# A change to a kernel

A Trainium2 kernel in raw Bass. Each change is traced through the code before it is run; then its result is given, and at the end why.

## The inputs

The reference program's inputs, by name, type and shape:

~~~text
L0_attn_x: float32 [16, 512, 128]
L0_attn_w_q: float32 [128, 128]
L0_attn_w_k: float32 [128, 32]
L0_attn_w_v: float32 [128, 32]
L0_attn_w_o: float32 [128, 128]
L0_ffn_Wr: float32 [8, 128]
L0_ffn_br: float32 [8]
L0_ffn_W1: float32 [8, 512, 128]
L0_ffn_b1: float32 [8, 512]
L0_ffn_W2: float32 [8, 128, 512]
L0_ffn_b2: float32 [8, 128]
L0_ffn_gamma: float32 [128]
L0_ffn_beta: float32 [128]
~~~

## The kernel

This version passes the check below. Parts that the changes do not touch are left out, as marked.

~~~python
import numpy as np
import concourse.bass as bass
from concourse import mybir
from contextlib import ExitStack
BATCH, SEQ, D = 16, 512, 128
HEADS, KV, HD = 16, 4, 8
REP = HEADS // KV
E, F = 8, 512
P = 128
T = SEQ // P
FC = F // P
QK = (HEADS + KV) * HD
QKV = QK + KV * HD
CAP, EPS, THETA = 50.0, 1e-5, 10000.0
TERMS = 8
ROWS = TERMS * HD
SLOT = 1024
MASKS = 5
DW = D + 2
SLOTS = 5
TILES = BATCH * T
PICKS = 2
HALVES = 2
HB = BATCH // HALVES
HT = HB * T
NT = HT * PICKS + E - 1
NSLOT = HALVES * NT
LAG, H_LAG = 4, 2
STEPS = BATCH * KV
X_RING, O_RING = 9, 4
LEAD = X_RING // 2
W_RING, B_RING = 4, 8
X_LOADS = 4
PICK_RING = 3
W_LOADS = 10
MISC_RING = 2
T_RING = 3
ZERO_ROWS, ZERO_DMAS = 9, 8
assert ZERO_ROWS * ZERO_DMAS >= NT
NEWTON = 11
FIRST_SLOT_STEP, LAST_SLOT_STEP = 12, 55
FIRST_SCATTER, SCATTERS_A_STEP = (3, 19), (8, 6)
COMBINE_AT = {36 + 2 * c: c for c in range(HB)} | {56 + c: HB + c for c in range(HB)}
GROUPS = [range(0, 4), range(4, 8), range(8, 12), range(12, 14), range(14, 16)]
FINISH = {43: [0], 44: [1], 45: [2], 46: [3], 51: [4], 52: [5], 53: [6], 54: [7], 60: [8], 61: [9], 62: [10, 11], 63: [12, 13]}
def opening():
# ... lines 47 to 50 left out
    for k, part in enumerate(rms):
# ... lines 52 to 56 left out
        if k + 2 < HB:
            out += [("x_norm", k + 2)]
    return out + [("k_transpose", 0, 0), ("k_transpose", 0, 1)] + [("q_transpose", 0, t) for t in range(T)]
def router_extras():
    at = {n: [] for n in range(STEPS + KV)}
# ... lines 62 to 73 left out
    at[18] += [("count", 1), ("total", 1), ("rank", 1)]
    return at
def attention_step(b, g):
    def s(k):
        return ("scores", b, g, k)
    return ((("normalise_x", b + 1), s(0), s(1), "slot", ("y_transpose", b - 1, 2), s(2), "slot", ("exp", b, 0, 0),
             ("x_transpose", b + 1), s(3), ("pv", b - 1, 3, 0), "slot", s(4), ("pv", b - 1, 3, 1), "slot", ("exp", b, 0, 1),
             ("qkv", b + 1, 0), ("qkv", b + 1, 1), "slot"),
# ... lines 82 to 90 left out
def make_order():
    out, extras = opening(), router_extras()
    slots_done, scattered = 0, [0, 0]
    for n in range(STEPS + KV):
        b, g = n // KV, n % KV
        step = list(attention_step(b, g))
        span = LAST_SLOT_STEP - FIRST_SLOT_STEP
        want = (NSLOT + LAG) * min(max(n + 1 - FIRST_SLOT_STEP, 0), span) // span
        count = want - slots_done
        places = [i for i, part in enumerate(step) if part == "slot"]
# ... lines 101 to 104 left out
        step = [part for part in step if part != "slot"]
        if not count:
            for u, k in ((0, 1), (1, 4)):
                step.remove(("exp", b, g, u))
# ... lines 109 to 127 left out
        for part in step:
            if part[0] in ATTENTION and not 0 <= part[1] < BATCH:
                continue
            out.append(part)
    assert slots_done == NSLOT + LAG and scattered == [HT * PICKS] * 2
    out += [("finish", c) for c in GROUPS[-1]]
    assert len(set(out)) == len(out)
    return out
ATTENTION = ("normalise_x", "scores", "y_transpose", "exp", "x_transpose", "pv", "qkv", "qk_rms", "y_tok", "split", "out_proj",
             "k_transpose", "q_transpose")
MISC = ("y_transpose", "y_tok", "out_proj", "x_transpose", "qkv", "k_transpose", "q_transpose", "slot", "router_transpose", "router",
        "count", "total", "rank")
ORDER = make_order()
USE = {part: n for n, part in enumerate(part for part in ORDER if part[0] in MISC)}
def diag_slots():
    place = {}
    for pair in range(2):
        first, second = (0, 1) if pair == 0 else (3, 4)
        for a in range(2):
            h = 2 * pair + a
            place[h, 0] = first * SLOT + 512 * a
            place[h, 3] = second * SLOT + 512 * a
            place[h, 1] = second * SLOT + 512 * a + 128
            place[h, 2] = 2 * SLOT + 512 * a + 256 * pair
    return place
PLACE = diag_slots()
def build_program(nc, x, w_q, w_k, w_v, w_o, b1t, w1t, w2t, wrt, br, b2, gamma, beta, rope, out):
# ... lines 155 to 157 left out
    ALU = mybir.AluOpType
    ACT = mybir.ActivationFunctionType
    X = mybir.AxisListType.X
    ctx = ExitStack()
    with ctx:
        def sb(name, shape, dt=f32):
            return ctx.enter_context(nc.sbuf_tensor(name, shape, dt))
        def sem(name):
            return ctx.enter_context(nc.semaphore(name))
        rows_in = [nc.dram_tensor(f"rows_in{h}", [ZERO_DMAS * ZERO_ROWS * P, DW], f32).ap() for h in range(HALVES)]
        rows_out = [nc.dram_tensor(f"rows_out{h}", [PICKS * (HT * P + ZERO_ROWS * P), D], f32).ap() for h in range(HALVES)]
# ... lines 169 to 176 left out
        br_sb = sb("br_sb", [P, E])
        b1_t = [sb(f"b1_t{i}", [P, FC]) for i in range(B_RING)]
        b2_t = [sb(f"b2_t{i}", [P, D]) for i in range(W_RING)]
        gb = sb("gb", [P, 2, D])
# ... lines 181 to 184 left out
        before = sb("before", [P, P], bf16)
# ... lines 186 to 214 left out
        slot_i = sb("slot_i", [P, PICKS, TILES], i32)
        tile_e = sb("tile_e", [P, NSLOT], i32)
        tile_rev = sb("tile_rev", [P, NSLOT])
        xsT = [sb(f"xsT{i}", [P, P]) for i in range(T_RING)]
        hT = [sb(f"hT{i}", [P, F]) for i in range(T_RING)]
        o_row = [sb(f"o_row{i}", [P, D]) for i in range(O_RING)]
        o_idx = [sb(f"o_idx{i}", [P, 1], i32) for i in range(O_RING)]
        xs = [sb(f"xs{i}", [P, DW]) for i in range(X_RING)]
        space = sb("space", [P, 3456])
        def cuts(of=space):
            at = [0]
            def cut(n, dt=f32):
                v = of[:, at[0]:at[0] + n]
                at[0] += n
                assert at[0] <= of.shape[1], at[0]
                return v if dt == f32 else v.bitcast(dt)
            return cut
        cut = cuts()
        lg = cut(HT * E).rearrange("p (t e) -> p t e", e=E)
        both = cut(2 * HT * E)
        lg2 = both[:, 0:HT * E].rearrange("p (t e) -> p t e", e=E)
        r_tmp = both[:, HT * E:2 * HT * E].rearrange("p (t e) -> p t e", e=E)
        rank = both.rearrange("p (e c) -> p e c", e=E)
        oh_b = cut(PICKS * HT * E // 2, bf16).rearrange("p (e c) -> p e c", e=E)
        tot_b = cut(E * P // 2, bf16).rearrange("p (e c) -> p e c", e=E)
        cmp = cut((E - 1) * NT).rearrange("p (e n) -> p e n", e=E - 1)
        tile_f = cut(NT)
        m12 = cut(PICKS * HT).rearrange("p (j t) -> p j t", j=PICKS)
        r_idx = cut(HT)
        gap = cut(HT)
        gap_e = cut(HT)
        slot_f = cut(PICKS * HT).rearrange("p (j t) -> p j t", j=PICKS)
        nt, inc1, inc2, start = (cut(E) for _ in range(4))
        cnt_i = cut(E, i32)
        rxT = [cut(T * P) for _ in range(2)]
        cut = cuts()
        picked = [cut(T * PICKS * D).rearrange("p (t j d) -> p t j d", t=T, j=PICKS) for _ in range(PICK_RING)]
        c_mv = cut(TILES * 2).rearrange("p (t k) -> p t k", k=2)
        c_ve, c_rstd, c_tmp = (cut(TILES) for _ in range(3))
        zero_rows = probs[1][:, 0:ZERO_ROWS * DW]
        ps_score = [ctx.enter_context(nc.psum_tensor(f"ps_score{i}", [P, SLOT], f32)) for i in range(2)]
        ps_y = ctx.enter_context(nc.psum_tensor("ps_y", [P, SEQ], f32))
        ps_hid = ctx.enter_context(nc.psum_tensor("ps_hid", [P, F], f32))
        ps_misc = [ctx.enter_context(nc.psum_tensor(f"ps_misc{i}", [P, 512], f32)) for i in range(MISC_RING)]
        x_loaded = [sem(f"x_loaded{i}") for i in range(X_LOADS)]
        w_loaded, consts_made = sem("w_loaded"), sem("consts_made")
        zeroed, zero_made = [sem(f"zeroed{i}") for i in range(HALVES)], sem("zero_made")
        stat_done, aggr_done, ln_chain = sem("stat_done"), sem("aggr_done"), sem("ln_chain")
        shift_ready, act_xn, dve_xn, router_xn = sem("shift_ready"), sem("act_xn"), sem("dve_xn"), sem("router_xn")
        route, gap_ready, gap_exp, slots_ready = sem("route"), sem("gap_ready"), sem("gap_exp"), sem("slots_ready")
        onehot_ready, tot_ready = sem("onehot_ready"), sem("tot_ready")
        scattered = [sem(f"scattered{i}") for i in range(HALVES)]
        tile_e_ready = sem("tile_e_ready")
        xn_ready = sem("xn_ready")
        misc_full, misc_free = sem("misc_full"), [sem(f"misc_free{i}") for i in range(MISC_RING)]
        qk_ready, sq_ready = sem("qk_ready"), sem("sq_ready")
        ms_ready, rms_chain = sem("ms_ready"), sem("rms_chain")
        qkn_ready, rope_ready, rope_step = sem("qkn_ready"), sem("rope_ready"), sem("rope_step")
        rows_ready, split_ready = sem("rows_ready"), sem("split_ready")
        kq_ready, beta_added = sem("kq_ready"), sem("beta_added")
        score_full, score_free = sem("score_full"), sem("score_free")
        exp_done, mask_done = sem("exp_done"), sem("mask_done")
        pv_done, y_free = sem("pv_done"), sem("y_free")
        den_ready = sem("den_ready")
        xs_loaded = [sem(f"xs_loaded{i}") for i in range(X_RING)]
        w1_loaded = [sem(f"w1_loaded{i}") for i in range(W_RING)]
        w2_loaded = [sem(f"w2_loaded{i}") for i in range(W_RING)]
        hid_full, hid_free = sem("hid_full"), sem("hid_free")
        o_ready = sem("o_ready")
        o_stored = [sem(f"o_stored{i}") for i in range(O_RING)]
        picked_in = [sem(f"picked_in{i}") for i in range(PICK_RING)]
        ids_made = sem("ids_made")
        parted, summed, c_stats, c_mv_ready = sem("parted"), sem("summed"), sem("c_stats"), sem("c_mv_ready")
        c_chain = sem("c_chain")
        fin_chain, combined = sem("fin_chain"), sem("combined")
        out_stored = sem("out_stored")
        def fill(pe, part):
            n = USE[part]
            if n >= MISC_RING:
                pe.wait_ge(misc_free[n % MISC_RING], n // MISC_RING)
            return ps_misc[n % MISC_RING]
        def drain(eng, part):
            n = USE[part]
            eng.wait_ge(misc_full, n + 1)
            return ps_misc[n % MISC_RING], misc_free[n % MISC_RING]
        def freed(part):
            n = USE[part]
            return misc_free[n % MISC_RING], n // MISC_RING + 1
        roots = [part for part in ORDER if part[0] == "root"]
        def root_done(c):
            k = [r[1] <= c < r[2] for r in roots].index(True)
            return (k + 1) * (NEWTON + 1)
        def finished(c):
            return [part[1] for part in ORDER if part[0] == "finish"].index(c) + 1
        block = ctx.enter_context(nc.Block())
        @block.sync
        def _(sp):
            def weights(pairs):
                for dst, src in pairs:
                    sp.dma_start(dst, src).then_inc(w_loaded, 16)
            for b in range(BATCH):
                q = b % X_LOADS
                if b >= X_LOADS:
                    sp.wait_ge(x_loaded[q], 16 * (b // X_LOADS))
                sp.dma_start(x_res[:, b * T * D:(b + 1) * T * D].rearrange("p (t d) -> p t d", t=T),
                             x[b].rearrange("(t p) d -> p t d", p=P)).then_inc(x_loaded[q], 16)
                if b == 0:
                    weights(((w_qkv[:, 0:HEADS * HD], w_q), (w_qkv[:, HEADS * HD:QK], w_k), (w_qkv[:, QK:QKV], w_v)))
                elif b == X_LOADS - 1:
                    weights(((wr_sb[:, :], wrt), (br_sb[:, :], br.rearrange("(o e) -> o e", o=1).broadcast_to([P, E])),
                             (cos2[:, :, :], rope[0].rearrange("(t p) d -> p t d", p=P)),
                             (sin2[:, :, :], rope[1].rearrange("(t p) d -> p t d", p=P)), (w_out[:, :], w_o),
                             (gb[:, 0, :], gamma.rearrange("(o e) -> o e", o=1).broadcast_to([P, D])),
                             (gb[:, 1, :], beta.rearrange("(o e) -> o e", o=1).broadcast_to([P, D]))))
            sp.wait_ge(zero_made, 2)
            span = P * ZERO_ROWS
            for h in range(HALVES):
                for n in range(ZERO_DMAS):
                    sp.dma_start(rows_in[h][n * span:(n + 1) * span, :].rearrange("(p r) d -> p (r d)", r=ZERO_ROWS),
                                 zero_rows).then_inc(zeroed[h], 16)
            def load_rows(n):
                if n % NT == 0:
                    sp.wait_ge(scattered[n // NT], 16 * HT * PICKS)
                sp.dma_start(xs[n % X_RING][:, :], rows_in[n // NT][n % NT * P:(n % NT + 1) * P, :]).then_inc(xs_loaded[n % X_RING], 16)
            def load_w1(n):
                if n % NT == 0:
                    sp.wait_ge(tile_e_ready, 2 * (n // NT + 1))
                if n >= W_RING:
                    sp.wait_ge(hid_full, n - W_RING + 1)
                e = sp.value_load(tile_e[0:1, n:n + 1], min_val=0, max_val=E - 1)
                sp.dma_start(w1_t[n % W_RING][:, :], w1t[:, bass.ds(e * F, F)]).then_inc(w1_loaded[n % W_RING], 16)
                sp.dma_start(b1_t[n % B_RING][:, :], b1t[:, bass.ds(e * FC, FC)]).then_inc(w1_loaded[n % W_RING], 16)
            def load_w2(n):
                e = sp.value_load(tile_e[0:1, n:n + 1], min_val=0, max_val=E - 1)
                sp.dma_start(w2_t[n % W_RING][:, :].rearrange("p (k d) -> p k d", d=D),
                             w2t[:, bass.ds(e * FC, FC), :]).then_inc(w2_loaded[n % W_RING], 16)
                sp.dma_start(b2_t[n % W_RING][:, :], b2[bass.ds(e, 1), :].broadcast_to([P, D])).then_inc(w2_loaded[n % W_RING], 16)
            def slot(s):
                if s == 0:
                    for n in range(LEAD):
                        load_rows(n)
                    load_w1(0)
                if s + LEAD < NSLOT:
                    load_rows(s + LEAD)
                if s + 1 < NSLOT:
                    load_w1(s + 1)
                m = s - LAG
                if m >= 0:
                    sp.wait_ge(o_ready, m + 1)
                if s < NSLOT:
                    load_w2(s)
            def picks(c):
                if c % HB == 0:
                    done = NT * (c // HB + 1)
                    for k in range(O_RING):
                        sp.wait_ge(o_stored[k], 16 * len(range(k, done, O_RING)))
                if c >= PICK_RING:
                    sp.wait_ge(summed, c - PICK_RING + 1)
                rows = PICKS * T * P
                sp.dma_start(picked[c % PICK_RING],
                             rows_out[c // HB][c % HB * rows:(c % HB + 1) * rows, :].rearrange("(t p j) d -> p t j d", p=P, j=PICKS))\
                    .then_inc(picked_in[c % PICK_RING], 16)
            def finish(c):
                sp.wait_ge(combined, finished(c))
                sp.dma_start(out[c].rearrange("(t p) d -> p t d", p=P),
                             u[:, c % HB * T:(c % HB + 1) * T, :]).then_inc(out_stored, 16)
# ... lines 381 to 427 left out
            def scatter(h, n):
                if n == 0:
                    pool.wait_ge(slots_ready, h + 1)
                    pool.wait_ge(zeroed[h], 16 * ZERO_DMAS)
                    pool.wait_ge(router_xn, h + 1)
                    pool.wait_ge(ids_made, 1)
                t, j = h * HT + n // PICKS, n % PICKS
                pool.indirect_dma_start(rows_in[h], bass.IndirectOffsetOnAxis(ap=slot_i[:, j, t:t + 1], axis=0),
                                        xn_half[:, t % HT, :], None).then_inc(scattered[h], 16)
            def slot(s):
                m = s - LAG
                if m >= 0:
                    pool.wait_ge(o_ready, m + 1)
                    pool.indirect_dma_start(rows_out[m // NT], bass.IndirectOffsetOnAxis(ap=o_idx[m % O_RING][:, :], axis=0),
                                            o_row[m % O_RING][:, :], None).then_inc(o_stored[m % O_RING], 16)
            for part, *a in ORDER:
                if part == "exp":
                    mask(*a)
                elif part == "scatter":
                    scatter(*a)
                elif part == "slot":
                    slot(*a)
        @block.scalar
        def _(act):
            def tanh(b, g, k):
                n = b * 4 + g
                if n == 1 and k == 0:
                    for h in range(HALVES):
                        act.wait_ge(zeroed[h], 16 * ZERO_DMAS)
                act.wait_ge(score_full, n * SLOTS + (k + 1))
                if k == 0 and n >= 2:
                    act.wait_ge(pv_done, n - 1)
                nc.scalar.activation(probs[g % 2][:, k * SLOT:(k + 1) * SLOT], ps_score[(SLOTS * g + k) % 2][:, :],
                                     ACT.Tanh, scale=1.0 / (CAP * HD ** 0.5)).then_inc(score_free, 1)
            def exp(b, g, unit):
                k0, k1 = ((0, 2), (2, SLOTS))[unit]
                act.wait_ge(score_free, (b * 4 + g) * SLOTS + k1)
                v = probs[g % 2][:, k0 * SLOT:k1 * SLOT]
                nc.scalar.activation(v, v, ACT.Exp, scale=CAP).then_inc(exp_done, 1)
            def x_norm(c):
                act.wait_ge(shift_ready, [c < r[2] for r in roots].index(True) + 1)
                for t in range(c * T, (c + 1) * T):
                    last = nc.scalar.activation(xn_half[:, t, 0:D], x_res[:, t * D:(t + 1) * D], ACT.Identity,
                                                scale=rstd[:, t:t + 1], bias=shift[:, t:t + 1])
                last.then_inc(act_xn, 1)
            def take_router(part):
                bank, free = drain(act, part)
                nc.scalar.activation(rxT[part[1] % 2], bank[:, :], ACT.Copy).then_inc(free, 1)
            def gap_exponent(h):
                act.wait_ge(gap_ready, h + 1)
                nc.scalar.activation(gap_e, gap, ACT.Exp).then_inc(gap_exp, 1)
            def hidden(s):
                m = s - H_LAG
                if not 0 <= m < NSLOT:
                    return
                act.wait_ge(hid_full, m + 1)
                for c in range(FC):
                    last = nc.scalar.activation(hT[m % T_RING][:, c * P:(c + 1) * P], ps_hid[:, c * P:(c + 1) * P],
                                                ACT.Relu, bias=b1_t[m % B_RING][:, c:c + 1])
                last.then_inc(hid_free, 1)
            for item in ORDER:
                part, *a = item
                if part == "scores":
                    tanh(*a)
                elif part == "exp":
                    exp(*a)
                elif part == "x_norm":
                    if a[0] < HB:
                        x_norm(*a)
                elif part == "router_transpose":
                    if a[0] < HB:
                        take_router(item)
                elif part == "count":
                    gap_exponent(*a)
                elif part == "slot":
                    hidden(*a)
        @block.tensor
        def _(pe):
            pe.wait_ge(consts_made, 12)
            def scores(b, g, k):
                par, n = b % 2, (b * 4 + g) * SLOTS + k
                if g == 0 and k == 0:
                    pe.wait_ge(kq_ready, b + 1)
                if n >= 2:
                    pe.wait_ge(score_free, n - 1)
                dst = ps_score[n % 2]
                for (h, i), at in sorted(PLACE.items(), key=lambda it: (it[1] % 512, it[1])):
                    if at // SLOT != k:
                        continue
                    head = REP * g + h
                    at -= k * SLOT
                    cols = SEQ - P * i
                    rows = slice(ROWS * (head % 2), ROWS * (head % 2) + ROWS)
                    last = nc.tensor.matmul(dst[:, at:at + cols], kT[par][rows, (g - head % 2) % KV, i * P:(i + 1) * P],
                                            qT[par][rows, head // 2, i * P:SEQ], start=(at % 512 == 0), stop=True,
                                            skip_group_check=True)
                last.then_inc(score_full, 1)
            def pv(b, g, half):
                n = b * 4 + g
                if half == 0:
                    pe.wait_ge(mask_done, n * MASKS + MASKS)
                    if n >= 1:
                        pe.wait_ge(y_free, n)
                for i in (0,) if half == 0 else range(1, T):
                    for h in range(REP):
                        at = PLACE[h, i]
                        last = nc.tensor.matmul(ps_y[32 * h:32 * h + 32, i * P:SEQ], v_aug[b % 2][:, i, g, :],
# ... lines 535 to 538 left out
            def four_transposes(bank, part):
                for t in range(T):
                    last = nc.tensor.transpose(bank[:, t * P:(t + 1) * P], part(t), ident[:, :])
                last.then_inc(misc_full, 1)
            def y_transpose(item):
                _, b, g = item
                pe.wait_ge(y_free, b * 4 + (g + 1))
                four_transposes(fill(pe, item), lambda t: y_raw[g % 2][:, t * P:(t + 1) * P])
            def y_tok_transpose(item):
                pe.wait_ge(*freed(("y_transpose", item[1], KV - 1)))
                four_transposes(fill(pe, item), lambda t: y_tok[:, t, :])
            def out_proj(item):
                pe.wait_ge(*freed(("y_tok", item[1])))
                bank = fill(pe, item)
                for t in range(T):
                    last = nc.tensor.matmul(bank[:, t * P:(t + 1) * P], yT[:, t * P:(t + 1) * P], w_out[:, :],
                                            start=(t == 0), stop=True, skip_group_check=True)
                last.then_inc(misc_full, 1)
            def x_transpose(item):
                pe.wait_ge(xn_ready, item[1] * T + T)
                four_transposes(fill(pe, item), lambda t: xn[:, t, :])
            def qkv(item):
                _, b, half = item
                if b == 0:
                    pe.wait_ge(w_loaded, 16 * W_LOADS)
                pe.wait_ge(*freed(("x_transpose", b)))
                bank = fill(pe, item)
                for v in range(2):
                    t = 2 * half + v
                    last = nc.tensor.matmul(bank[:, v * QKV:(v + 1) * QKV], xnT[:, t * P:(t + 1) * P], w_qkv[:, :],
                                            start=(v == 0), stop=True, skip_group_check=True)
                last.then_inc(misc_full, 1)
            def k_transpose(item):
                _, b, which = item
                pe.wait_ge(rows_ready, b * 9 + 9)
                bank = fill(pe, item)[:, :].bitcast(bf16)
                for v in range(2):
                    for t in range(T):
                        at, pair = (v * T + t) * P, 2 * which + v
                        last = nc.tensor.transpose(bank[:, at:at + P],
                                                   k_rows[:, t, pair:pair + 2, :, :].rearrange("p v r d -> p (v r d)"),
                                                   ident_b[:, :])
                last.then_inc(misc_full, 1)
            def q_transpose(item):
                t = item[2]
                bank = fill(pe, item)[:, :].bitcast(bf16)
                for j in range(HEADS // 2):
                    last = nc.tensor.transpose(bank[:, j * P:(j + 1) * P],
                                               q_rows[:, t, 2 * j:2 * j + 2, :, :].rearrange("p h r d -> p (h r d)"),
                                               ident_b[:, :])
                last.then_inc(misc_full, 1)
            def router_transpose(item):
                c = item[1]
                if c < HB:
                    pe.wait_ge(act_xn, c + 1)
                else:
                    pe.wait_ge(dve_xn, (c - HB + 1) * T)
                four_transposes(fill(pe, item), lambda t: xn_half[:, (c * T + t) % HT, 0:D])
            def router(item):
                c = item[1]
                pe.wait_ge(*freed(("router_transpose", c)))
                bank = fill(pe, item)
                for t in range(T):
                    last = nc.tensor.matmul(bank[:, t * E:(t + 1) * E], rxT[c % 2][:, t * P:(t + 1) * P], wr_sb[:, :],
                                            start=(t == 0), stop=True, skip_group_check=True)
                last.then_inc(misc_full, 1)
            def count(item):
                pe.wait_ge(onehot_ready, PICKS * (item[1] + 1))
                bank = fill(pe, item)
                for e in range(E):
                    last = nc.tensor.matmul(bank[0:PICKS * HT, e:e + 1], oh_b[:, e, :], ones_b[:, :], start=(e == 0), stop=True,
                                            skip_group_check=True)
                last.then_inc(misc_full, 1)
            def total(item):
                pe.wait_ge(*freed(("count", item[1])))
                bank = fill(pe, item)
                for e in range(E):
                    last = nc.tensor.matmul(bank[:, e:e + 1], tot_b[0:PICKS * HT, e, :], ones_b[0:PICKS * HT, :], start=(e == 0), stop=True,
                                            skip_group_check=True)
                last.then_inc(misc_full, 1)
            def rank_rows(item):
                bank = fill(pe, item)
                c = PICKS * HT
                nc.tensor.matmul(bank[:, :].rearrange("p (e c) -> p e c", e=E), before[:, :], oh_b[:, :, :],
                                 start=True, stop=False, skip_group_check=True)
                for e in range(E):
                    last = nc.tensor.matmul(bank[:, e * c:(e + 1) * c], tot_b[0:c, e, :], before[0:c, 0:c],
                                            start=False, stop=True, skip_group_check=True)
                last.then_inc(misc_full, 1)
            def slot(item):
                s = item[1]
                bank = fill(pe, item)
                if s < NSLOT:
                    pe.wait_ge(xs_loaded[s % X_RING], 16 * (s // X_RING + 1))
                    last = nc.tensor.transpose(bank[:, 0:P], xs[s % X_RING][:, 0:D], ident[:, :])
                m = s - LAG
                if m >= 0:
                    pe.wait_ge(w2_loaded[m % W_RING], 32 * (m // W_RING + 1))
                    pe.wait_ge(hid_free, m + 1)
                    for c in range(FC):
                        last = nc.tensor.matmul(bank[:, P:2 * P], hT[m % T_RING][:, c * P:(c + 1) * P],
                                                w2_t[m % W_RING][:, c * P:(c + 1) * P], start=(c == 0 and s >= NSLOT),
                                                stop=(c == FC - 1), skip_group_check=True)
                last.then_inc(misc_full, 1)
                m = s - H_LAG
                if 0 <= m < NSLOT:
                    pe.wait_ge(w1_loaded[m % W_RING], 32 * (m // W_RING + 1))
                    pe.wait_ge(*freed(("slot", m)))
                    if m >= 1:
                        pe.wait_ge(hid_free, m)
                    for c in range(FC):
                        last = nc.tensor.matmul(ps_hid[:, c * P:(c + 1) * P], w1_t[m % W_RING][:, c * P:(c + 1) * P],
                                                xsT[m % T_RING][:, :], start=(c == 0), stop=True, skip_group_check=True)
                    last.then_inc(hid_full, 1)
            for item in ORDER:
                part, *a = item
                if part == "scores":
                    scores(*a)
                elif part == "pv":
                    pv(*a)
                elif part == "y_transpose":
                    y_transpose(item)
                elif part == "y_tok":
                    y_tok_transpose(item)
                elif part == "out_proj":
                    out_proj(item)
                elif part == "x_transpose":
                    x_transpose(item)
                elif part == "qkv":
                    qkv(item)
                elif part == "k_transpose":
                    k_transpose(item)
                elif part == "q_transpose":
                    q_transpose(item)
                elif part == "router_transpose":
                    router_transpose(item)
                elif part == "router":
                    router(item)
                elif part == "count":
                    count(item)
                elif part == "total":
                    total(item)
                elif part == "rank":
                    rank_rows(item)
                elif part == "slot":
                    slot(item)
        @block.vector
        def _(dve):
            V = nc.vector
            V.memset(zero_rows, 0.0).then_inc(zero_made, 1)
            def newton(sem_, base, a, y, tmp, parts=(0, 1)):
                def step(n):
                    for k, ins in enumerate((lambda: V.tensor_tensor(tmp, y, y, ALU.mult),
                                             lambda: V.scalar_tensor_tensor(tmp, tmp, -0.5, a, ALU.mult, ALU.mult),
                                             lambda: V.scalar_tensor_tensor(y, tmp, 1.5, y, ALU.add, ALU.mult))):
                        dve.wait_ge(sem_, base + 3 * n + k + 2)
                        ins().then_inc(sem_, 1)
                if 0 in parts:
                    V.tensor_scalar(tmp.bitcast(i32), a.bitcast(i32), 1, None, ALU.logical_shift_right).then_inc(sem_, 1)
                    dve.wait_ge(sem_, base + 1)
                    V.tensor_scalar(y.bitcast(i32), tmp.bitcast(i32), -1.0, float(0x5f3759df), ALU.mult, ALU.add).then_inc(sem_, 1)
                    step(0)
                if 1 in parts:
                    step(1)
                    step(2)
            def row_stats(b):
                dve.wait_ge(x_loaded[b % X_LOADS], 16 * (b // X_LOADS + 1))
                for t in range(T):
                    V.bn_stats(stats[b % 2][:, t, :], x_res[:, (b * T + t) * D:(b * T + t + 1) * D]).then_inc(stat_done, 1)
                dve.wait_ge(stat_done, b * T + T)
                for t in range(T):
                    V.bn_aggr(mv[:, b * T + t, :], stats[b % 2][:, t, :]).then_inc(aggr_done, 1)
            def row_root(item):
                _, b0, b1 = item
                base = roots.index(item) * (NEWTON + 1)
                v = slice(b0 * T, b1 * T)
                dve.wait_ge(aggr_done, b1 * T)
                V.tensor_scalar(ve[:, v], mv[:, v, 1], EPS, None, ALU.add).then_inc(ln_chain, 1)
                dve.wait_ge(ln_chain, base + 1)
                newton(ln_chain, base + 1, ve[:, v], rstd[:, v], nr_tmp[:, v])
                if b1 <= HB:
                    dve.wait_ge(ln_chain, base + 1 + NEWTON)
                    V.scalar_tensor_tensor(shift[:, v], mv[:, v, 0], -1.0, rstd[:, v], ALU.mult, ALU.mult).then_inc(shift_ready, 1)
            def x_norm(c):
                if c == HB:
                    dve.wait_ge(scattered[0], 16 * HT * PICKS)
                dve.wait_ge(ln_chain, root_done(c))
                for t in range(c * T, (c + 1) * T):
                    V.tensor_scalar(xn_half[:, t - HT, 0:D], x_res[:, t * D:(t + 1) * D], mv[:, t:t + 1, 0], rstd[:, t:t + 1],
                                    ALU.subtract, ALU.mult).then_inc(dve_xn, 1)
            def normalise(b):
                dve.wait_ge(ln_chain, root_done(b))
                for t in range(T):
                    V.tensor_scalar(xn[:, t, :], x_res[:, (b * T + t) * D:(b * T + t + 1) * D],
                                    mv[:, b * T + t:b * T + t + 1, 0], rstd[:, b * T + t:b * T + t + 1],
                                    ALU.subtract, ALU.mult).then_inc(xn_ready, 1)
            def take(item, dst):
                bank, free = drain(dve, item)
                V.tensor_copy(dst, bank[:, :]).then_inc(free, 1)
            def take_qkv(item):
                _, b, half = item
                if b == 0:
                    dve.wait_ge(consts_made, 12)
                    dve.wait_ge(w_loaded, 16 * W_LOADS)
                bank, free = drain(dve, item)
                bank = bank[:, 0:2 * QKV].rearrange("p (u c) -> p u c", u=2)
                V.tensor_copy(qk[:, 2 * half:2 * half + 2, :, :].rearrange("p u h d -> p u (h d)"),
                              bank[:, :, 0:QK]).then_inc(qk_ready, 1)
                V.tensor_copy(v_aug[b % 2][:, 2 * half:2 * half + 2, :, 0:HD],
                              bank[:, :, QK:QKV].rearrange("p u (g d) -> p u g d", g=KV)).then_inc(free, 1)
            def qk_square(b):
                dve.wait_ge(qk_ready, 2 * b + 2)
                V.tensor_tensor(qk_a[:, :, :, :], qk[:, :, :, :], qk[:, :, :, :], ALU.mult).then_inc(sq_ready, 1)
                dve.wait_ge(sq_ready, b + 1)
                V.tensor_reduce(ms[:, :], qk_a[:, :, :, :].rearrange("p t h d -> p (t h) d"), X, ALU.add).then_inc(ms_ready, 1)
                dve.wait_ge(ms_ready, 2 * b + 1)
                V.tensor_scalar(ms[:, :], ms[:, :], 1.0 / HD, EPS, ALU.mult, ALU.add).then_inc(ms_ready, 1)
            def qk_root(b, parts):
                dve.wait_ge(ms_ready, 2 * b + 2)
                newton(rms_chain, b * NEWTON, ms[:, :], rms[:, :], rms_tmp[:, :], parts)
            by_head = [P, T, HEADS + KV, HD]
            def qk_scale(b):
                dve.wait_ge(rms_chain, b * NEWTON + NEWTON)
                v = qk[:, :, :, :].rearrange("p t h d -> p (t h) d")
                V.tensor_tensor(v, v, rms[:, :].unsqueeze(2).broadcast_to([P, T * (HEADS + KV), HD]), ALU.mult).then_inc(qkn_ready, 1)
                dve.wait_ge(qkn_ready, b + 1)
                V.tensor_tensor(qk_a[:, :, :, :], qk[:, :, :, :], cos2[:, :, :].unsqueeze(2).broadcast_to(by_head),
                                ALU.mult).then_inc(rope_step, 1)
            def qk_rotate(b):
                for half in range(2):
                    o, s = HD // 2 * half, HD // 2 * (1 - half)
                    V.tensor_tensor(qk_b[:, :, :, o:o + HD // 2], qk[:, :, :, s:s + HD // 2],
                                    sin2[:, :, o:o + HD // 2].unsqueeze(2).broadcast_to([P, T, HEADS + KV, HD // 2]),
                                    ALU.mult).then_inc(rope_step, 1)
                dve.wait_ge(rope_step, 3 * b + 3)
                V.tensor_tensor(qk_a[:, :, :, :], qk_a[:, :, :, :], qk_b[:, :, :, :], ALU.add).then_inc(rope_ready, 1)
            qk_rms = (qk_square, lambda b: qk_root(b, (0,)), lambda b: qk_root(b, (1,)), qk_scale, qk_rotate)
            def split_first(b):
                dve.wait_ge(rope_ready, b + 1)
                V.tensor_copy(parts[0][:, :, :, :], qk_a[:, :, :, :]).then_inc(split_ready, 1)
                dve.wait_ge(split_ready, 4 * b + 1)
                V.tensor_tensor(qk_b[:, :, :, :], qk_a[:, :, :, :], parts[0][:, :, :, :], ALU.subtract).then_inc(split_ready, 1)
            def split_rest(b):
                dve.wait_ge(split_ready, 4 * b + 2)
                V.tensor_copy(parts[1][:, :, :, :], qk_b[:, :, :, :]).then_inc(split_ready, 1)
                dve.wait_ge(split_ready, 4 * b + 3)
                V.tensor_tensor(parts[2][:, :, :, :], qk_b[:, :, :, :], parts[1][:, :, :, :], ALU.subtract).then_inc(split_ready, 1)
# ... lines 786 to 798 left out
            def take_k(item):
                _, b, which = item
                bank, free = drain(dve, item)
                V.tensor_copy(kT[b % 2][:, 2 * which:2 * which + 2, :],
                              bank[:, :].bitcast(bf16).rearrange("p (u c) -> p u c", u=2)).then_inc(free, 1)
            def take_q(item):
                _, b, t = item
                bank, free = drain(dve, item)
                V.tensor_copy(qT[b % 2][:, :, t * P:(t + 1) * P],
                              bank[:, :].bitcast(bf16).rearrange("p (j c) -> p j c", c=P)).then_inc(free, 1)
                if t == T - 1:
                    for back in range(2):
                        dve.wait_ge(*freed(("q_transpose", b, t - back)))
                    dve.sem_inc(kq_ready, 1)
            def take_y(b, g):
                dve.wait_ge(pv_done, b * 4 + (g + 1))
                V.tensor_copy(y_raw[g % 2][:, :], ps_y[:, :]).then_inc(y_free, 1)
# ... lines 816 to 826 left out
            def add_out(item):
                b = item[1]
                bank, free = drain(dve, item)
                v = x_res[:, b * T * D:(b + 1) * T * D]
                V.tensor_tensor(v, v, bank[:, :], ALU.add).then_inc(free, 1)
                dve.wait_ge(*freed(item))
                v = v.rearrange("p (t d) -> p t d", t=T)
                V.tensor_tensor(v, v, gb[:, 1, :].unsqueeze(1).broadcast_to([P, T, D]), ALU.add).then_inc(beta_added, 1)
            steps = [0]
            def link(ins):
                ins.then_inc(route, 1)
                steps[0] += 1
                dve.wait_ge(route, steps[0])
            by_e = [P, HT, E]
            rev = rev_e[:, :].unsqueeze(1).broadcast_to(by_e)
            def take_logits(item):
                c = item[1]
                bank, free = drain(dve, item)
                t = c % HB * T
                V.tensor_tensor(lg[:, t:t + T, :], bank[:, 0:T * E].rearrange("p (t e) -> p t e", e=E),
                                br_sb[:, :].unsqueeze(1).broadcast_to([P, T, E]), ALU.add).then_inc(free, 1)
            def top(h):
                for back in range(2):
# ... lines 850 to 853 left out
                for j in range(PICKS):
                    link(V.tensor_reduce(m12[:, j, :], logits, X, ALU.max))
                    link(V.tensor_tensor(r_tmp, logits, m12[:, j, :].unsqueeze(2).broadcast_to(by_e), ALU.is_equal))
                    link(V.tensor_tensor(r_tmp, r_tmp, rev, ALU.mult))
                    link(V.tensor_reduce(r_idx, r_tmp, X, ALU.max))
                    link(V.tensor_tensor(r_tmp, rev, r_idx.unsqueeze(2).broadcast_to(by_e), ALU.is_equal))
                    V.tensor_copy(oh_b[:, :, j * HT:(j + 1) * HT], r_tmp.rearrange("p t e -> p e t")).then_inc(onehot_ready, 1)
                    if j == 0:
                        V.tensor_copy(xn_half[:, :, D + 1], r_idx).then_inc(router_xn, 1)
                        link(V.scalar_tensor_tensor(lg2.rearrange("p t e -> p (t e)"), r_tmp.rearrange("p t e -> p (t e)"),
                                                    -1e30, lg.rearrange("p t e -> p (t e)"), ALU.mult, ALU.add))
                        logits = lg2
                V.tensor_tensor(gap, m12[:, 1, :], m12[:, 0, :], ALU.subtract).then_inc(gap_ready, 1)
            def spread_count(item):
                n = PICKS * HT
                bank, free = drain(dve, item)
                V.tensor_copy(tot_b[0:n], bank[0:n, 0:E].unsqueeze(2).broadcast_to([n, E, P])).then_inc(free, 1)
            incl = inc2
            def starts(item):
                bank, free = drain(dve, item)
                V.tensor_scalar(cnt_i, bank[:, 0:E], float(P - 1), None, ALU.add).then_inc(free, 1)
                dve.wait_ge(*freed(item))
                link(V.tensor_scalar(cnt_i, cnt_i, 7, None, ALU.logical_shift_right))
                link(V.tensor_copy(nt, cnt_i))
                a, b_ = nt, inc2
                for sh in (1, 2, 4):
                    link(V.tensor_copy(b_[:, 0:sh], a[:, 0:sh]))
                    link(V.tensor_tensor(b_[:, sh:E], a[:, sh:E], a[:, 0:E - sh], ALU.add))
                    a, b_ = b_, (inc2 if b_ is inc1 else inc1)
                assert a is incl
                link(V.tensor_tensor(start, incl, nt, ALU.subtract))
                link(V.tensor_scalar(start, start, float(P), None, ALU.mult))
            def place_rows(item):
                h = item[1]
                bank, free = drain(dve, item)
                v = slice(h * HT, (h + 1) * HT)
                V.tensor_tensor(rank, bank[:, :].rearrange("p (e c) -> p e c", e=E),
                                start.unsqueeze(2).broadcast_to([P, E, PICKS * HT]), ALU.add).then_inc(free, 1)
                dve.wait_ge(*freed(item))
                link(V.tensor_tensor(rank, rank, oh_b, ALU.mult))
                link(V.tensor_reduce(slot_f.rearrange("p j t -> p (j t)"), rank.rearrange("p e c -> p c e"), X, ALU.add))
                V.tensor_copy(slot_i[:, :, v], slot_f).then_inc(slots_ready, 1)
                n = slice(h * NT, (h + 1) * NT)
                link(V.tensor_tensor(cmp, slot_nr[:, :].unsqueeze(1).broadcast_to([P, E - 1, NT]),
                                     incl[:, 0:E - 1].unsqueeze(2).broadcast_to([P, E - 1, NT]), ALU.is_ge))
                link(V.tensor_reduce(tile_f, cmp.rearrange("p e n -> p n e"), X, ALU.add))
                V.tensor_scalar(tile_rev[:, n], tile_f, -1.0, float(E), ALU.mult, ALU.add).then_inc(tile_e_ready, 1)
                V.tensor_copy(tile_e[:, n], tile_f).then_inc(tile_e_ready, 1)
                dve.wait_ge(gap_exp, h + 1)
                link(V.tensor_scalar(weight[:, v], gap_e, 1.0, None, ALU.add))
                link(V.reciprocal(weight[:, v], weight[:, v]))
            def slot(item):
                s = item[1]
                m = s - LAG
                bank, free = drain(dve, item)
                if s < NSLOT:
                    last = V.tensor_copy(xsT[s % T_RING][:, :], bank[:, 0:P])
                if m >= 0:
                    if m >= O_RING:
                        dve.wait_ge(o_stored[m % O_RING], 16 * (m // O_RING))
                    V.scalar_tensor_tensor(o_idx[m % O_RING][:, :], xs[m % X_RING][:, D + 1:D + 2], tile_rev[:, m:m + 1],
                                           xs[m % X_RING][:, D:D + 1], ALU.not_equal, ALU.add)
                    last = V.tensor_tensor(o_row[m % O_RING][:, :], bank[:, P:2 * P], b2_t[m % W_RING][:, :], ALU.add)
                last.then_inc(free, 1)
                if m >= 0:
                    dve.wait_ge(*freed(item))
                    V.tensor_tensor(o_row[m % O_RING][:, :], o_row[m % O_RING][:, :], xs[m % X_RING][:, 0:D], ALU.add).then_inc(o_ready, 1)
            def sum_picks(c):
                both = picked[c % PICK_RING]
                dve.wait_ge(picked_in[c % PICK_RING], 16 * (c // PICK_RING + 1))
                V.tensor_tensor(both[:, :, 0, :], both[:, :, 0, :], both[:, :, 1, :], ALU.subtract).then_inc(parted, 1)
                dve.wait_ge(parted, c + 1)
                if c == HB:
                    dve.wait_ge(out_stored, 16 * HB)
                tiles = range(c * T, (c + 1) * T)
                for t in tiles:
                    last = V.scalar_tensor_tensor(u[:, t % HT, :], both[:, t % T, 0, :], weight[:, t:t + 1], both[:, t % T, 1, :],
                                                  ALU.mult, ALU.add)
                last.then_inc(summed, 1)
                dve.wait_ge(summed, c + 1)
                for t in tiles:
                    last = V.bn_stats(stats[0][:, t % T, :], u[:, t % HT, :])
                last.then_inc(c_stats, 1)
                dve.wait_ge(c_stats, c + 1)
                for t in tiles:
                    last = V.bn_aggr(c_mv[:, t, :], stats[0][:, t % T, :])
                last.then_inc(c_mv_ready, 1)
            def group_root(i):
                v = slice(GROUPS[i][0] * T, (GROUPS[i][-1] + 1) * T)
                base = i * (NEWTON + 1)
                dve.wait_ge(c_mv_ready, GROUPS[i][-1] + 1)
                V.tensor_scalar(c_ve[:, v], c_mv[:, v, 1], EPS, None, ALU.add).then_inc(c_chain, 1)
                dve.wait_ge(c_chain, base + 1)
                newton(c_chain, base + 1, c_ve[:, v], c_rstd[:, v], c_tmp[:, v])
            def finish(c):
                group = [c in group for group in GROUPS].index(True)
                dve.wait_ge(c_chain, (group + 1) * (NEWTON + 1))
                dve.wait_ge(beta_added, c + 1)
                for t in range(c * T, (c + 1) * T):
                    v = u[:, t % HT, :]
                    last = V.scalar_tensor_tensor(v, v, c_mv[:, t:t + 1, 0], gb[:, 0, :], ALU.subtract, ALU.mult)
                last.then_inc(fin_chain, 1)
                dve.wait_ge(fin_chain, finished(c))
                for t in range(c * T, (c + 1) * T):
                    v = u[:, t % HT, :]
                    last = V.scalar_tensor_tensor(v, v, c_rstd[:, t:t + 1], x_res[:, t * D:(t + 1) * D], ALU.mult, ALU.add)
                last.then_inc(combined, 1)
            for item in ORDER:
                part, *a = item
                if part == "stats":
                    row_stats(*a)
                elif part == "root":
                    row_root(item)
                elif part == "x_norm":
                    if a[0] >= HB:
                        x_norm(*a)
                elif part == "normalise_x":
                    normalise(*a)
                elif part == "x_transpose":
                    take(item, xnT[:, :])
                elif part == "qkv":
                    take_qkv(item)
                elif part == "qk_rms":
                    qk_rms[a[1]](a[0])
                elif part == "split":
                    split[a[1]](a[0])
                elif part == "k_transpose":
                    take_k(item)
                elif part == "q_transpose":
                    take_q(item)
                elif part == "pv":
                    if a[2] == 1:
                        take_y(a[0], a[1])
                elif part == "y_transpose":
                    normalise_y(item)
                elif part == "y_tok":
                    take(item, yT[:, :])
                elif part == "out_proj":
                    add_out(item)
                elif part == "router_transpose":
                    if a[0] >= HB:
                        take(item, rxT[a[0] % 2])
                elif part == "router":
                    take_logits(item)
                elif part == "top":
                    top(*a)
                elif part == "count":
                    spread_count(item)
                elif part == "total":
                    starts(item)
                elif part == "rank":
                    place_rows(item)
                elif part == "slot":
                    slot(item)
                elif part == "sum":
                    sum_picks(*a)
                elif part == "group_root":
                    group_root(*a)
                elif part == "finish":
                    finish(*a)
def kernel(**inputs):
    import concourse.bacc as bacc
    from concourse.bass_utils import run_bass_kernel_spmd
    nc = bacc.Bacc("TRN2", target_bir_lowering=False, num_devices=1)
    get = {n: np.asarray(a) for n, a in inputs.items()}
    inv_freq = (1.0 / THETA ** (np.arange(0, HD, 2, dtype=np.float32) / np.float32(HD))).astype(np.float32)
    angle = np.arange(SEQ, dtype=np.float32)[:, None] * inv_freq[None, :]
    cos, sin = np.cos(angle), np.sin(angle)
    rope = np.stack([np.concatenate([cos, cos], 1), np.concatenate([-sin, sin], 1)])
    laid = {
        "x": get["L0_attn_x"],
        "w_q": get["L0_attn_w_q"], "w_k": get["L0_attn_w_k"], "w_v": get["L0_attn_w_v"], "w_o": get["L0_attn_w_o"],
        "b1t": get["L0_ffn_b1"].reshape(E * FC, P).T,
        "w1t": get["L0_ffn_W1"].transpose(2, 0, 1).reshape(D, E * F),
        "w2t": get["L0_ffn_W2"].transpose(0, 2, 1).reshape(E * FC, P, D).transpose(1, 0, 2),
        "wrt": get["L0_ffn_Wr"].T,
        "br": get["L0_ffn_br"], "b2": get["L0_ffn_b2"], "gamma": get["L0_ffn_gamma"], "beta": get["L0_ffn_beta"],
        "rope": rope.astype(np.float32),
    }
    laid = {n: np.ascontiguousarray(a) for n, a in laid.items()}
    args = {n: nc.dram_tensor(f"in_{n}", a.shape, mybir.dt.from_np(a.dtype), kind="ExternalInput").ap() for n, a in laid.items()}
    out = nc.dram_tensor("out_0", (BATCH, SEQ, D), mybir.dt.float32, kind="ExternalOutput").ap()
    build_program(nc, out=out, **args)
    r = run_bass_kernel_spmd(nc, [{f"in_{n}": a for n, a in laid.items()}], core_ids=[0])
    return r.results[0]["out_0"]
~~~

## The check

Each version is built for the chip and then run in the instruction-level simulator with its race detector on. The run must end, and the outputs must be finite and agree with the reference within bounds. A version can fail by a data race, a semaphore race, a deadlock, NaN or inf, wrong values, a read of memory that it has not written, or a refusal by the build. The simulator fills memory that was never written with NaN and refuses most reads of bytes that still belong to an earlier tile.

## Change 1, to the kernel above

~~~diff
--- before.py
+++ after.py
@@ -279,7 +279,7 @@
         xs_loaded = [sem(f"xs_loaded{i}") for i in range(X_RING)]
         w1_loaded = [sem(f"w1_loaded{i}") for i in range(W_RING)]
         w2_loaded = [sem(f"w2_loaded{i}") for i in range(W_RING)]
-        hid_full, hid_free = sem("hid_full"), sem("hid_free")
+        hid_full, hid_free, hid_free_v = sem("hid_full"), sem("hid_free"), sem("hid_free_v")
         o_ready = sem("o_ready")
         o_stored = [sem(f"o_stored{i}") for i in range(O_RING)]
         picked_in = [sem(f"picked_in{i}") for i in range(PICK_RING)]
@@ -481,7 +481,7 @@
                 if not 0 <= m < NSLOT:
                     return
                 act.wait_ge(hid_full, m + 1)
-                for c in range(FC):
+                for c in range(FC - 1):
                     last = nc.scalar.activation(hT[m % T_RING][:, c * P:(c + 1) * P], ps_hid[:, c * P:(c + 1) * P],
                                                 ACT.Relu, bias=b1_t[m % B_RING][:, c:c + 1])
                 last.then_inc(hid_free, 1)
@@ -635,6 +635,7 @@
                 if m >= 0:
                     pe.wait_ge(w2_loaded[m % W_RING], 32 * (m // W_RING + 1))
                     pe.wait_ge(hid_free, m + 1)
+                    pe.wait_ge(hid_free_v, m + 1)
                     for c in range(FC):
                         last = nc.tensor.matmul(bank[:, P:2 * P], hT[m % T_RING][:, c * P:(c + 1) * P],
                                                 w2_t[m % W_RING][:, c * P:(c + 1) * P], start=(c == 0 and s >= NSLOT),
@@ -646,6 +647,7 @@
                     pe.wait_ge(*freed(("slot", m)))
                     if m >= 1:
                         pe.wait_ge(hid_free, m)
+                        pe.wait_ge(hid_free_v, m)
                     for c in range(FC):
                         last = nc.tensor.matmul(ps_hid[:, c * P:(c + 1) * P], w1_t[m % W_RING][:, c * P:(c + 1) * P],
                                                 xsT[m % T_RING][:, :], start=(c == 0), stop=True, skip_group_check=True)
@@ -918,6 +920,14 @@
                 if m >= 0:
                     dve.wait_ge(*freed(item))
                     V.tensor_tensor(o_row[m % O_RING][:, :], o_row[m % O_RING][:, :], xs[m % X_RING][:, 0:D], ALU.add).then_inc(o_ready, 1)
+            def last_hidden(s):
+                m = s - H_LAG
+                if not 0 <= m < NSLOT:
+                    return
+                dve.wait_ge(hid_full, m + 1)
+                c = FC - 1
+                V.tensor_scalar(hT[m % T_RING][:, c * P:F], ps_hid[:, c * P:F], b1_t[m % B_RING][:, c:FC], 0.0, ALU.add, ALU.max)\
+                    .then_inc(hid_free_v, 1)
             def sum_picks(c):
                 both = picked[c % PICK_RING]
                 dve.wait_ge(picked_in[c % PICK_RING], 16 * (c // PICK_RING + 1))
@@ -1005,6 +1015,7 @@
                     place_rows(item)
                 elif part == "slot":
                     slot(item)
+                    last_hidden(*a)
                 elif part == "sum":
                     sum_picks(*a)
                 elif part == "group_root":
~~~

### Trace

1. The hunks in order.
   - Semaphores: `hid_free_v` is added beside `hid_full` and `hid_free`.
   - Scalar `hidden`: the loop becomes `range(FC - 1)`, so columns 0:384 of `hT[m % T_RING]` are written from columns 0:384 of `ps_hid`. `hid_free` is still incremented on the last activation.
   - Tensor `slot`, down projection: `pe.wait_ge(hid_free_v, m + 1)` is added.
   - Tensor `slot`, up projection: `pe.wait_ge(hid_free_v, m)` is added under `if m >= 1`.
   - Vector: a new `last_hidden` reads `ps_hid[:, 384:512]` and `b1_t[m % 8][:, 3:4]`, writes `hT[m % 3][:, 384:512]`, and increments `hid_free_v`.
   - Vector dispatch: `last_hidden(*a)` is called after `slot(item)`.

2. Constants and counts. HB = 8, HT = 32, NT = 64 + 7 = 71, NSLOT = 142, FC = 4, F = 512. Slots run over s = 0..145. `last_hidden` returns for s = 0 and 1, acts for m = 0..141 at s = 2..143, and returns at s = 144 and 145. That gives 142 increments of `hid_free_v`. The largest down-projection wait is at s = 145, m = 141, for 142. The counts meet. One extra semaphore adds little: the printed declarations, rings included, stay below the 256 on the core, of which some are reserved.

3. Operands of the new instruction. The output is fp32 in SBUF, [128, 128]. The input is fp32 in PSUM, [128, 128], the only tensor input, and the Vector engine may read PSUM. The bias is a [P, 1] fp32 operand in SBUF, the second scalar is the immediate 0.0, and the operations are ADD then MAX. With c = 3, `c * P:F` is 384:512 and `c:FC` is 3:4. The result is max(ps + b1, 0), the same as Relu with a bias. Nothing here is illegal or wrong in value.

4. Is `b1_t` loaded before Vector reads it? `load_w1(n)` puts two increments of 16 on `w1_loaded[n % 4]`, and PE waits for `32 * (m // W_RING + 1)` before the up projection that raises `hid_full`. Vector waits for `hid_full >= m + 1`, so the bias has landed. Can it be overwritten early? The load for n = m + 8 waits for `hid_full >= m + 5`. That up projection, of index m + 4, had waited for `hid_free_v >= m + 4`, which covers Vector's read of index m. For m = 0: the load of n = 8 waits for 5, and PE reached 5 only after `hid_free_v >= 4`. Closed.

5. Can Vector overwrite `hT` too soon? For m = 3 the buffer is `hT[0]`, and its previous reader is the down projection of m = 0 at s = 4. Vector's write for m = 3 comes at s = 5 after `hid_full >= 4`. PE raises that after its s = 4 matmuls, and the Trainium skill's TensorE page says matmuls start and complete in program order. The write is therefore ordered after the read. The next down projection of that buffer, m = 3 at s = 7, waits for both `hid_free >= 4` and `hid_free_v >= 4`, so all 512 columns are ready. Closed for both engines, whose written ranges are disjoint.

6. Can PE overwrite `ps_hid` while either engine reads it? Up projection m waits for `hid_free >= m` and `hid_free_v >= m`. For m = 1 both must be 1, so both readers of m = 0 are done. For m = 70 both must be 70; for m = 141 both must be 141. Closed. The same waits keep `hid_full` from advancing past an unfinished wait: its increment to m + 2 needs `hid_free_v >= m + 1`, which comes after Vector's wait for m + 1.

7. Could Vector's new wait make a cycle? At s = 2, Vector first drains and frees the misc bank of slot 2, then waits for `hid_full >= 1`. PE raises it in its own slot 2 after `w1_loaded[0]` and `freed(("slot", 0))`, which Vector gave at s = 0. At s = 7, m = 5: PE needs both free semaphores at 5, given by both engines at s = 6. `load_w1(5)` was issued in SP's slot 4 and waits for `hid_full >= 2`, already reached. SP's `o_ready` waits concern older rows, and Vector increments `o_ready` in `slot(item)` before entering `last_hidden`. At s = 143 the pattern is the same. No printed edge points forward. Parts of `make_order` are left out, but all engines walk the same ORDER.

8. Are the two readers of `ps_hid` ordered against each other? `ps_hid` is `[P, F]` in fp32: 512 × 4 = 2048 bytes per partition, one full bank, all four quadrants. Scalar for m = 0 has `act.wait_ge(hid_full, m + 1)` and then reads columns 0:384 in three activations. Vector for m = 0 has `dve.wait_ge(hid_full, m + 1)` and then reads columns 384:512. Both waits are met by the same PE increment. Neither engine waits for `hid_free` or `hid_free_v`; only PE does.

9. Does the disjointness of the columns save this? The Trainium skill's PSUM page says that two different engines on one bank and 32-partition quadrant at once raise `PSUM_COLLISION`, with ScalarE read against VectorE read included, also at disjoint columns. Colliding reads mostly return wrong data. Here both reads cover partitions 0:128 of one bank, so every quadrant is shared.

10. Does another dependency happen to order them? Vector's preceding `slot` waits on `misc_full` and `o_stored`, not on Scalar's hidden part of the same m. Scalar's next items wait on score or probability semaphores, not on `hid_free_v`. Ordering through PE returns only after both reads. The pair is unordered from m = 0 at s = 2, and repeats for all 142 values of m.

11. Weighing. Operands, `b1_t` and `hT` lifetimes, PE's overwrite of `ps_hid`, counts and progress all close. What remains is the unordered Scalar and Vector access to the single `ps_hid` bank, present structurally at every slot and met first at m = 0. The residual doubt is whether the detector reports read against read within one bank; if it does not, the values would be right. The forecast is a data race in the form of a PSUM bank conflict.

Verdict before the run: it fails with a data race (chance of passing: 23 in 100).

### Result

The version failed with a data race.

~~~text
PsumBankConflict: PSUM bank conflict (core 0): Activation READ(ps_hid) and the earlier DVE READ(ps_hid) both use PSUM bank 5, partitions 0-31, and nothing orders them: the earlier instruction is DVE instruction #468 and engine Activation is only synchronized with DVE instructions through #460.
Prior Instruction I-17109 : DVE TensorScalarPtr wait:S[hid_full]>=1 out=[dt.float32@hT0_set+384:[[512, 128], [1, 128]]] in=[dt.float32@ps_hid_set+384:[[512, 128], [1, 128]], dt.float32@b1_t0_set+3:[[4, 128], [1, 1]], 0] op0=AluOpType.add reverse0=False op1=AluOpType.max reverse1=False apply_transpose=False is_tensor_scalar_addr=False is_scalar_tensor_tensor=False is_tensor_tensor_scan=False negate_second_output=False  update:S[hid_free_v]++1
Current Instruction I-7968 : ACT Activation wait:S[hid_full]>=1 out=[dt.float32@hT0_set:[[512, 128], [1, 128]]] in=[dt.float32@ps_hid_set:[[512, 128], [1, 128]], dt.float32@b1_t0_set:[[4, 128], [1, 1]], 1, 0] func=ActivationFunctionType.Relu 
~~~

## Trying a fix

Steps 8 to 10 found this: DVE #468 reads `ps_hid` columns 384:512, Activation I-7968 columns 0:128, both on `hid_full` >= 1, in bank 5; Activation knows DVE only through #460. One reader must wait for the other; `hid_free` already marks Scalar's end, so `last_hidden` should wait there.

~~~diff
--- before.py
+++ after.py
@@ -926,4 +926,5 @@
                     return
                 dve.wait_ge(hid_full, m + 1)
+                dve.wait_ge(hid_free, m + 1)
                 c = FC - 1
                 V.tensor_scalar(hT[m % T_RING][:, c * P:F], ps_hid[:, c * P:F], b1_t[m % B_RING][:, c:FC], 0.0, ALU.add, ALU.max)\
~~~

Vector's read of index m now follows Scalar's last read of m, and Scalar's reads of m + 1 follow Vector's through `hid_free_v` and `hid_full`. Increment m + 2 of `hid_free` comes after Vector's wait for m + 1, so its count is safe. The new risk is a cycle: Scalar must reach `hidden(s)` without later Vector work. The printed waits point only backwards in ORDER, so little doubt remains, mostly over left-out lines. Chance of passing: 93 in 100.

The patched version passed the check.

The run confirms that the new wait orders the two reads and brings no cycle. The patched version was not run on a chip. The patch cures the fault and Vector keeps its quarter, but the overlap of Scalar and Vector on one m is given up. A separate bank was not free: the printed PSUM tensors fill all 8. The older `hid_full` wait in `last_hidden` is now implied by `hid_free`.

## Why change 1 failed

The deciding rule, from the message and the Trainium skill's PSUM page, is that two engines' accesses to one bank and quadrant need an order, even for reads of disjoint columns. Before the change Scalar alone read `ps_hid`, and PE waited for `hid_free` before overwriting it. On a chip, harm comes when the reads overlap in time: a `PSUM_COLLISION` error and mostly wrong data.

The trace in hindsight. The forecast was right. Step 8 decided it, step 9 supplied the bank rule, and step 10 rightly found no indirect order. Its lists of waits are incomplete: Vector's `slot` also waits on `misc_free`, and Scalar's `gap_exponent` waits on `gap_ready`. Neither orders the two reads of one m.

The recounts hold: 142 increments of `hid_free_v`, and the load for n = m + 8 waiting for `hid_full` at m + 5.

The result settles step 11's doubt: the checker does report read against read at disjoint columns of one bank. Step 7 touched the left-out part of `make_order`, but the finding does not rest on it. The trace named no second fault, and the patched version showed none.

To carry over. When a second engine takes part of the work of draining a PSUM tile, check whether both parts lie in one 2 KiB bank and share a 32-partition quadrant; if so, disjoint columns and a shared "full" semaphore are not enough, even for two reads.
